# A change to a kernel

A Trainium2 kernel in Tile for eight cores. Each change is traced through the code before it is run; then its result is given, and at the end why.

## The reference

~~~python
import numpy as np
import jax
import jax.numpy as jnp
def _softmax(x, axis=-1):
    return jax.nn.softmax(x, axis=axis)
def _gelu(x):
    return jax.nn.gelu(x, approximate=True)
def _silu(x):
    return jax.nn.silu(x)
def _sigmoid(x):
    return jax.nn.sigmoid(x)
def _layernorm(x, axis=-1, eps=1e-5):
    m = jnp.mean(x, axis=axis, keepdims=True)
    v = jnp.var(x, axis=axis, keepdims=True)
    return (x - m) / jnp.sqrt(v + eps)
def _scatter_add(tgt, idx, src, axis=0):
    return tgt.at[idx].add(src)
def _segment_sum(src, seg, n):
    return jax.ops.segment_sum(src, seg, n)
kernel_name = 'mk_adj_preln_d2_adj_512_4bbcff'
def setup_float32(seed: int = 0):
    np.random.seed(seed)
    _w = jnp.asarray
    def _rec_inputs():
        import jax
        import jax.numpy as jnp
        _gk = jax.random.key(0)
        x = -0.0003929 + 0.9999 * jax.random.normal(jax.random.fold_in(_gk, 1), (128, 128, 512), jnp.float32)
        _w = (1.0 + jnp.arange(128, dtype=jnp.float32)) ** -0.5
        _w = _w / _w.mean()
        _pij = jnp.clip(0.0625 * _w[:, None] * _w[None, :], 0.0, 1.0)
        _a = jax.random.uniform(jax.random.fold_in(_gk, 2), (128, 128)) < _pij
        _a = jnp.logical_or(_a, jnp.eye(128, dtype=bool))
        _af = _a.astype(jnp.float32)
        _af = _af * jax.random.uniform(jax.random.fold_in(_gk, 3), (128, 128), jnp.float32, 0.05, 1)
        adj = _af
        return x, adj
    x, adj = _rec_inputs()
    def _L0_gnn_setup():
        import jax, jax.numpy as jnp
        import numpy as np
        B, N, D, O = (8, 4096, 512, 512)
        key = jax.random.key(0)
        k1, k2, k3, k4 = jax.random.split(key, 4)
        x = jax.random.normal(k1, (B, N, D), dtype=jnp.float32)
        adj = jax.random.uniform(k2, (N, N), dtype=jnp.float32)
        weight = jax.random.normal(k3, (D, O), dtype=jnp.float32) * 0.02
        bias = jax.random.normal(k4, (O,), dtype=jnp.float32) * 0.02
        return {'x': x, 'adj': adj, 'weight': weight, 'bias': bias}
    _L0_gnn_all = _L0_gnn_setup()
    _L0_gnn_in = {k: v for k, v in _L0_gnn_all.items() if k in ('weight', 'bias', )}
    del _L0_gnn_all
    def _L1_gnn_setup():
        import jax, jax.numpy as jnp
        import numpy as np
        B, N, D, H = (16, 1025, 512, 8)
        LN_EPS = 1e-05
        def _make_mask(key, n):
            n_proto = n - 1
            adj = jax.random.bernoulli(key, 0.03, (n_proto, n_proto)).astype(jnp.float32)
            adj = jnp.clip(adj + adj.T + jnp.eye(n_proto, dtype=jnp.float32), 0.0, 1.0)
            mask = jnp.zeros((n, n), dtype=jnp.float32)
            mask = mask.at[0, :].set(1.0).at[:, 0].set(1.0)
            mask = mask.at[1:, 1:].set(adj)
            return mask
        key = jax.random.key(0)
        ks = jax.random.split(key, 7)
        s = 1.0 / np.sqrt(D)
        return {'x': jax.random.normal(ks[0], (B, N, D), dtype=jnp.float32), 'w_qkv': jax.random.uniform(ks[1], (D, 3 * D), dtype=jnp.float32, minval=-s, maxval=s), 'w_proj': jax.random.uniform(ks[2], (D, D), dtype=jnp.float32, minval=-s, maxval=s), 'b_proj': jnp.zeros((D,), dtype=jnp.float32), 'ln_gamma': jnp.ones((D,), dtype=jnp.float32), 'ln_beta': jnp.zeros((D,), dtype=jnp.float32), 'attn_mask': _make_mask(ks[3], N)}
    _L1_gnn_all = _L1_gnn_setup()
    _L1_gnn_in = {k: v for k, v in _L1_gnn_all.items() if k in ('w_qkv', 'w_proj', 'b_proj', 'ln_gamma', 'ln_beta', )}
    del _L1_gnn_all
    return {
        "x": x,
        "adj": adj,
        "L0_gnn_weight": _L0_gnn_in["weight"],
        "L0_gnn_bias": _L0_gnn_in["bias"],
        "L1_gnn_w_qkv": _L1_gnn_in["w_qkv"],
        "L1_gnn_w_proj": _L1_gnn_in["w_proj"],
        "L1_gnn_b_proj": _L1_gnn_in["b_proj"],
        "L1_gnn_ln_gamma": _L1_gnn_in["ln_gamma"],
        "L1_gnn_ln_beta": _L1_gnn_in["ln_beta"],
    }
def reference_float32(x, adj, L0_gnn_weight, L0_gnn_bias, L1_gnn_w_qkv, L1_gnn_w_proj, L1_gnn_b_proj, L1_gnn_ln_gamma, L1_gnn_ln_beta):
    import jax
    import jax.numpy as jnp
    def _L0_gnn_ref(x, adj, weight, bias):
        import jax, jax.numpy as jnp
        import numpy as np
        B, N, D, O = (8, 4096, 512, 512)
        y = jnp.einsum('nm,bmd->bnd', adj, x)
        out = jnp.einsum('bnd,do->bno', y, weight) + bias
        return out
    def _L1_gnn_ref(x, w_qkv, w_proj, b_proj, ln_gamma, ln_beta, attn_mask):
        import jax, jax.numpy as jnp
        import numpy as np
        B, N, D, H = (16, 1025, 512, 8)
        LN_EPS = 1e-05
        def _make_mask(key, n):
            n_proto = n - 1
            adj = jax.random.bernoulli(key, 0.03, (n_proto, n_proto)).astype(jnp.float32)
            adj = jnp.clip(adj + adj.T + jnp.eye(n_proto, dtype=jnp.float32), 0.0, 1.0)
            mask = jnp.zeros((n, n), dtype=jnp.float32)
            mask = mask.at[0, :].set(1.0).at[:, 0].set(1.0)
            mask = mask.at[1:, 1:].set(adj)
            return mask
        b, n, d = x.shape
        hd = d // H
        scale = hd ** (-0.5)
        qkv = (x @ w_qkv).reshape(b, n, 3, H, hd).transpose(2, 0, 3, 1, 4)
        q, k, v = (qkv[0], qkv[1], qkv[2])
        attn = jnp.einsum('bhnd,bhmd->bhnm', q, k) * scale
        attn = jnp.where(attn_mask[None, None] == 0, -jnp.inf, attn)
        attn = jax.nn.softmax(attn, axis=-1)
        o = jnp.einsum('bhnm,bhmd->bhnd', attn, v).transpose(0, 2, 1, 3).reshape(b, n, d)
        o = o @ w_proj + b_proj
        mu = jnp.mean(o, axis=-1, keepdims=True)
        var = jnp.mean(jnp.square(o - mu), axis=-1, keepdims=True)
        ln = (o - mu) * jax.lax.rsqrt(var + LN_EPS) * ln_gamma + ln_beta
        return o + ln
    h = jnp.maximum(_layernorm(x, axis=-1), 0.0)
    x = x + _L0_gnn_ref(h, adj, L0_gnn_weight, L0_gnn_bias)
    h = jnp.maximum(_layernorm(x, axis=-1), 0.0)
    x = x + _L1_gnn_ref(h, L1_gnn_w_qkv, L1_gnn_w_proj, L1_gnn_b_proj, L1_gnn_ln_gamma, L1_gnn_ln_beta, adj)
    return x
def setup_inputs():
    return {k: jnp.asarray(v).astype(jnp.bfloat16) for k, v in setup_float32(0).items()}
def reference(**inputs):
    out = reference_float32(**{k: v.astype(jnp.float32) for k, v in inputs.items()})
    return jax.tree.map(lambda v: v.astype(jnp.bfloat16), out)
~~~

## The kernel

This version passes the check below. Lines that stand in the diff are not repeated here, as marked.

~~~python
import concourse.bass as bass
import concourse.libnrt as libnrt
from concourse import mybir
from concourse.masks import make_identity
F32 = mybir.dt.float32
BF = mybir.dt.bfloat16
AF = mybir.ActivationFunctionType
OP = mybir.AluOpType
AX = mybir.AxisListType
ET = mybir.EngineType
NB = 16
N = 128
D = 512
H = 8
NEG = -1.0e30
# ... lines 16 to 80 stand in the diff
def _route(arm):
    rank = arm.logical % 8
    base = int(arm) - int(arm) % 8
    root = next(k for k in range(base, base + 8) if libnrt.ArmIdentity(k, n=ARMS).logical % 8 == 0)
    mask = libnrt.get_dma_mask_from_physical(int(arm) % 128, root % 128)
    return rank, root % 8, arm.pa.rid, mask
def kernel(tc, ins, outs):
    nc = tc.nc
    x, adj = ins["x"], ins["adj"]
    out = outs[0]
    out_v = out.rearrange("(r b) n d -> b r n d", r=8)
    from contextlib import ExitStack
    with ExitStack() as es:
# ... lines 94 to 99 stand in the diff
        ps_o = es.enter_context(tc.psum_pool(name="ps_o", bufs=1))
        engs = {"A": nc.scalar, "D": nc.vector, "P": nc.gpsimd}
        adj_sb = const.tile([N, N], BF, name="adj_sb")
        nc.scalar.dma_start(out=adj_sb[:], in_=adj[:, :])
        xs = [None] * NB
        def load_x(b, eng):
            t = xin.tile([N, D], BF, name="x_t")
            eng.dma_start(out=t[:], in_=x[b])
            xs[b] = t
# ... lines 109 to 133 stand in the diff
            for k in range(2):
                nc.sync.dma_start(out=wp[j * 64:(j + 1) * 64, 2 * k:2 * k + 2, :], in_=wp_v[j, :, k])
# ... lines 136 to 141 stand in the diff
        ident = const.tile([128, 128], BF, name="ident")
        make_identity(nc, ident[:])
        warm = const.tile([128, 128], BF, name="warm")
        nc.vector.memset(warm[:], 0.0)
        ones = const.tile([1, 128], BF, name="ones")
        nc.vector.memset(ones[:], 1.0)
        mhalf = const.tile([128, 1], F32, name="mhalf")
        nc.vector.memset(mhalf[:], -0.5)
        mask = const.tile([N, N], BF, name="mask")
        vbufs = []
        for i in range(4):
            v = const.tile([N, H, 65], BF, name=f"vb{i}")
            nc.vector.memset(v[:, :, 64:65], 1.0)
            vbufs.append(v)
        adjT = const.tile([N, N], BF, name="adjT")
        gather = nc.dram_tensor("gather", [NB, 7, N, D], BF)
        late = const.tile([N, NL, 7, D], BF, name="late")
        s_ps = ps_s.tile([128, 2, 4, 128], F32, name="s_ps")
        L = [dict() for _ in range(NB)]
# ... lines 161 to 170 stand in the diff
            else:
                engs[e].tensor_copy(out=out, in_=in_)
        def bn(b, key, src, part=""):
            s6 = L[b].get("s6" + key)
            if s6 is None:
                s6 = L[b]["s6" + key] = st.tile([128, 2, 6], F32, name="s6" + key)
            nc.vector.bn_stats(out=s6[:, 1 if part == "b" else 0, :], in_=src)
        def ag(b, key, k=1):
            mv = st.tile([128, 2], F32, name="mv" + key)
            nc.vector.bn_aggr(out=mv[:], in_=L[b]["s6" + key][:, 0:k, :])
            L[b]["mv" + key] = mv
            L[b]["mu" + key] = mv[:, 0:1]
        def ve(b, key, e):
            t = st.tile([128, 1], F32, name="ve" + key)
            engs[e].tensor_scalar(out=t[:], in0=L[b]["mv" + key][:, 1:2], scalar1=EPS, scalar2=None, op0=OP.add)
            L[b]["ve" + key] = t
        def rs(b, key):
            t = st.tile([128, 1], F32, name="rs" + key)
            nc.gpsimd.tensor_tensor(out=t[:], in0=L[b]["ve" + key][:], in1=mhalf[:], op=OP.pow)
            L[b]["rs" + key] = t[:]
        def o_h(b, e):
            h = wB.tile([N, D], BF, name="h")
            nc.vector.tensor_scalar(out=h[:], in0=xs[b][:], scalar1=L[b]["mu1"], scalar2=0.0, op0=OP.subtract, op1=OP.max)
            L[b]["h"] = h
        def o_adjr(b, e):
            adjr = wB.tile([N, N], BF, name="adjr")
            engs[e].tensor_scalar(out=adjr[:], in0=adjT[:], scalar1=L[b]["rs1"], scalar2=1.0, op0=OP.mult, op1=OP.mult)
            L[b]["adjr"] = adjr
        def o_xb(b, e):
            xb = wB.tile([N, D], BF, name="xb")
            engs[e].tensor_tensor(out=xb[:], in0=xs[b][:], in1=b0[:], op=OP.add)
            L[b]["xb"] = xb
        def o_y(b, e):
            h, adjr = L[b]["h"], L[b]["adjr"]
            t = ps.tile([128, D], F32, name="mm")
            for c in range(4):
                nc.tensor.matmul(t[:, c * 128:(c + 1) * 128], lhsT=h[:, c * 128:(c + 1) * 128], rhs=adjr[:], start=True, stop=True)
            L[b]["yp"] = t
        def o_yT(b, e):
# ... lines 210 to 232 stand in the diff
            z = L[b]["z2"]
            t = ps.tile([128, D], BF, name="mm")
            for c in range(4):
                nc.tensor.transpose(t[:, c * 128:(c + 1) * 128], z[:, c * 128:(c + 1) * 128], ident[:])
            L[b]["hTp"] = t
        def o_hT(b, e):
            hT = wB.tile([128, D], BF, name="hT")
            if e == "A":
                nc.scalar.activation(out=hT[:], in_=L[b]["hTp"][:], func=AF.Relu)
            else:
                nc.vector.tensor_scalar(out=hT[:], in0=L[b]["hTp"][:], scalar1=0.0, scalar2=None, op0=OP.max)
            L[b]["hT"] = hT
        def qk(b, i):
            hT = L[b]["hT"]
            t = ps.tile([128, D], F32, name="mm")
            for j in range(4):
                for c in range(4):
                    nc.tensor.matmul(t[:, j * 128:(j + 1) * 128], lhsT=wqkv[i][:, c, j * 128:(j + 1) * 128], rhs=hT[:, c * 128:(c + 1) * 128], start=c == 0, stop=c == 3)
            L[b]["QK"[i]] = t
        def o_qT(b, e):
            o = wB.tile([128, D], BF, name="qT")
            if e == "A":
                nc.scalar.mul(out=o[:], in_=L[b]["Q"][:], mul=0.125)
            else:
                nc.vector.tensor_scalar(out=o[:], in0=L[b]["Q"][:], scalar1=0.125, scalar2=None, op0=OP.mult)
            L[b]["qT"] = o
        def o_kT(b, e):
            o = wB.tile([128, D], BF, name="kT")
            copy(e, o[:], L[b]["K"][:])
            L[b]["kT"] = o
        def o_V(b, e):
            t = ps.tile([128, D], F32, name="mm")
            rows_mm(t[:], L[b]["hT"], wqkv[2], range(4))
            L[b]["vp"] = t
        def o_vb(b, e):
            copy(e, vbufs[b % 4][:, :, 0:64], L[b]["vp"][:].rearrange("p (h d) -> p h d", h=H))
        def o_S(b, e):
            qT, kT = L[b]["qT"], L[b]["kT"]
            if b == 0:
                for e in range(2):
                    nc.tensor.matmul(s_ps[:, e], lhsT=ident[:], rhs=mask[:].unsqueeze(1).to_broadcast([N, 4, N]), start=True, stop=False, skip_group_check=True)
            for j in range(4):
                for e in range(2):
                    nc.tensor.matmul(s_ps[:, e, j, :], lhsT=qT[e * 64:(e + 1) * 64, j * 128:(j + 1) * 128], rhs=kT[e * 64:(e + 1) * 64, j * 128:(j + 1) * 128], start=False, stop=j == 3, skip_group_check=True)
        def o_sd(b, e):
            nc.scalar.copy(out=s_ps[:].rearrange("p e j n -> p (e j) n"), in_=mask[:].unsqueeze(1).to_broadcast([N, 8, N]))
        def js(b, k):
            return (2 * k, 2 * k + 2) if b >= LB else (0, 4)
        def ks(b, k):
            return (k, k + 1) if b >= LB else (0, 2)
        def mx(b, k):
            lo, hi = ks(b, k)
            t = st.tile([128, 2, 4], F32, name=f"negm{k}")
            L[b]["negm", k] = t
            if k == 0:
                L[b]["negm", 1] = t
            nc.vector.tensor_reduce(out=t[:, lo:hi], in_=s_ps[:, lo:hi], axis=AX.X, op=OP.max, negate=True)
        def ex(b, k):
            L[b]["p", k] = wB.tile([128, 4, 128], BF, name=f"p{k}")
            for g in range(4):
                nc.scalar.activation(out=L[b]["p", k][:, g, :], in_=s_ps[:, k, g, :], func=AF.Exp, bias=L[b]["negm", k][:, k, g:g + 1], scale=1.0)
        def tp(b, k):
            if k == 0 or b >= LB:
                t = ps.tile([128, 8, 128], BF, name="mm")
                L[b]["pTp0"] = L[b].get("pTp0", t)
                L[b]["pTp1"] = t
            for g in range(4):
                nc.tensor.transpose(L[b][f"pTp{k}"][:, k * 4 + g, :], L[b]["p", k][:, g, :], ident[:])
        def pT(b, k, e):
            if b >= LB:
                L[b]["pT", k] = t = wB.tile([128, 4, 128], BF, name=f"pTs{k}")
                copy(e, t[:], L[b][f"pTp{k}"][:, k * 4:k * 4 + 4, :])
            else:
                t = wB.tile([128, 8, 128], BF, name="pT")
                copy(e, t[:], L[b]["pTp0"][:])
                L[b]["pT", 0], L[b]["pT", 1] = t[:, 0:4, :], t[:, 4:8, :]
        def av(b, k):
            if k == 0:
                o = ps_o.tile([128, 2, 512], F32, name="o_ps")
                L[b]["ov"] = o[:, :, 0:260].rearrange("p k (g f) -> p k g f", f=65)
            v = vbufs[b % 4]
            for g in range(4):
                nc.tensor.matmul(L[b]["ov"][:, k, g, :], lhsT=L[b]["pT", k][:, g, :], rhs=v[:, 2 * g + k, :], start=True, stop=True)
        def rec(b, k):
            lo, hi = ks(b, k)
            L[b]["r", k] = r = st.tile([128, 2, 4], F32, name=f"r{k}")
            nc.vector.reciprocal(out=r[:, lo:hi], in_=L[b]["ov"][:, lo:hi, :, 64])
        def on(b, k):
            lo, hi = ks(b, k)
            L[b]["on", k] = wB.tile([128, D], BF, name=f"on{k}")
            nc.vector.tensor_tensor(out=L[b]["on", k][:].rearrange("p (k g f) -> p k g f", k=2, f=64)[:, lo:hi], in0=L[b]["ov"][:, lo:hi, :, 0:64],
                                    in1=L[b]["r", k][:, lo:hi].unsqueeze(3).to_broadcast([128, hi - lo, 4, 64]), op=OP.mult)
        def tro(b, k):
            lo, hi = js(b, k)
            L[b]["oTp", k] = ps.tile([128, D], BF, name="mm")
            for c in range(lo, hi):
                nc.tensor.transpose(L[b]["oTp", k][:, c * 128:(c + 1) * 128], L[b]["on", k][:, c * 128:(c + 1) * 128], ident[:])
        def oT(b, k, e):
            lo, hi = js(b, k)
            L[b]["oT", k] = wB.tile([128, D], BF, name=f"oT{k}")
            copy(e, L[b]["oT", k][:, lo * 128:hi * 128], L[b]["oTp", k][:, lo * 128:hi * 128])
        def o_pr0(b, e):
            if b < LB:
                t = ps.tile([128, D], F32, name="mm")
                rows_mm(t[:], L[b]["oT", 0], wp, range(4))
                L[b]["pr"] = [t[:]]
            else:
                L[b]["pr"] = []
# ... lines 341 to 359 stand in the diff
            L[b]["w"] = w
        def o_z3(b, e):
            z = wB.tile([N, D], BF, name="z3")
            nc.vector.tensor_scalar(out=z[:], in0=L[b]["ob"][:], scalar1=L[b]["mu3"], scalar2=L[b]["rs3"], op0=OP.subtract, op1=OP.mult)
# ... lines 364 to 374 stand in the diff
            def send(b, e):
                ot = L[b]["ot"]
                first = not sent
                sent.append(b)
                for arm in tc.SwitchCoreId([ET.Pool, ET.SP], n=ARMS):
                    rank, pid, rid, mask_ = _route(arm)
                    if rank == 0:
                        base = int(arm) - int(arm) % 8
                        inc = 0
                        if first:
                            cc.wait_entry_barrier(synchronizes=[])
                        for k in range(base, base + 8):
                            if k != int(arm):
                                inc += libnrt.get_dma_mask_from_physical(k % 128, int(arm) % 128).bit_count()
                        nc.sync.dma_start(out=out_v[b, 0], in_=ot[:])
                        if b < NB - NL:
                            cc.wait_inc(cc.sems[b], inc, acquire=[gather[b]])
                            nc.sync.dma_start(out=out_v[b, 1:8], in_=gather[b])
                        else:
                            cc.wait_inc(cc.sems[b], inc, acquire=[late[:, b - NB + NL]])
                            nc.sync.dma_start(out=out_v[b, 1:8].rearrange("r n d -> n r d"), in_=late[:, b - NB + NL])
                    else:
# ... lines 397 to 408 stand in the diff
            for k in "123":
# ... lines 410 to 442 stand in the diff
~~~

## The check

Each version is built for the chip and then run in the instruction-level simulator with its race detector on. The run must end, and the outputs must be finite and agree with the reference within bounds. A version can fail by a data race, a semaphore race, a deadlock, NaN or inf, wrong values, a read of memory that it has not written, or a refusal by the build. The simulator fills memory that was never written with NaN and refuses most reads of bytes that still belong to an earlier tile. Tile gives a tile its slot at its first write; tiles of one tag take their slots in the order in which the code first writes them, while other ready work may be reordered; a deadlock over slots is found when the kernel is built.

## Change 1, to the kernel above

~~~diff
--- before.py
+++ after.py
@@ -16,65 +16,66 @@
 EPS = 1e-5
 ARMS = 256
 NL = 2
+F = 4
 LB = 14
 ORDER = """
-    bn1.0.D ag1.0.D ve1.0.D h.0.D rs1.0.P bn1.1.D adjr.0.P xb.0.D xb.1.D y.0.E ag1.1.D ve1.1.D h.1.D yT.0.A rs1.1.P
-    bn1.2.D o1.0.E adjr.1.P bn1.3.D xb.2.P ag1.2.D xb.3.D y.1.E x1.0.D yT.1.A ve1.2.D h.2.D x1b.0.P o1.1.E bn2.0.D ag1.3.D
-    ag2.0.D h.3.D rs1.2.P x1.1.D adjr.2.D ve1.3.D bn2.1.D y.2.E rs1.3.P yT.2.A x1b.1.D ag2.1.D adjr.3.D ve2.0.D o1.2.E
-    bn1.4.D rs2.0.P ve2.1.D ag1.4.D xb.4.P z2.0.D y.3.E h.4.D trh.0.E x1.2.D yT.3.A rs2.1.P hT.0.D o1.3.E ve1.4.D x1b.2.P
-    bn2.2.D z2.1.D K.0.E ag2.2.D x1.3.D rs1.4.P bn1.5.D trh.1.E x1b.3.P V.0.E kT.0.D hT.1.D xb.5.P Q.0.E adjr.4.D vb.0.D
-    ve2.2.D bn1.6.D K.1.E rs2.2.P qT.0.A bn2.3.D xb.6.P S.0.E z2.2.D kT.1.D y.4.E trh.2.E yT.4.A V.1.E ag2.3.D mx0.0.D
-    o1.4.E hT.2.D vb.1.A ve2.3.D bn1.7.D ex0.0.A rs2.3.P K.2.E ag1.5.D x1.4.D xb.7.P ex1.0.A h.5.D tp0.0.E ve1.5.D z2.3.D
-    Q.1.E rs1.5.P bn2.4.D kT.2.A adjr.5.P bn1.8.D sd.1.A tp1.0.E y.5.E qT.1.D xb.8.P trh.3.E yT.5.A pT0.0.D S.1.E hT.3.A
-    ag2.4.D ag1.6.D o1.5.E bn1.9.D h.6.D mx0.1.D K.3.E x1.5.D av0.0.E ex0.1.A av1.0.E V.2.E rec0.0.D ve1.6.D xb.9.P
-    ve2.4.D on0.0.D kT.3.A tp0.1.E bn2.5.D ex1.1.A tro0.0.E rs2.4.P Q.2.E vb.2.D rs1.6.P oT0.0.A ag2.5.D z2.4.D tp1.1.E
-    sd.2.A adjr.6.D Q.3.E ve2.5.D ag1.7.D bn1.10.D rs2.5.P h.7.D pT0.1.A ve1.7.D z2.5.D rs1.7.P ag1.8.D bn1.11.D qT.3.A
-    y.6.E h.8.D pr0.0.E qT.2.A adjr.7.D ve1.8.D ag1.9.D yT.6.A bn1.12.D rs1.8.P S.2.E h.9.D adjr.8.P ob0.0.D av0.1.E
-    av1.1.E y.7.E rec0.1.D y.8.E bn3a.0.D yT.7.A trh.4.E o1.6.E yT.8.A on0.1.D hT.4.A ag3.0.D mx0.2.D tro0.1.E K.4.E
-    oT0.1.A x1.6.D ex0.2.A pr0.1.E ve3.0.D w.0.D rs3.0.P ve1.9.D xb.10.D kT.4.A rs1.9.P trh.5.E bn2.6.D ex1.2.A tp0.2.E
-    x1b.4.P o1.7.E z3.0.D ob0.1.D hT.5.A zg.0.P ag2.6.D tp1.2.E ag1.10.D sd.3.A bn3a.1.D K.5.E x1.7.D adjr.9.P pT0.2.A
-    S.3.E ag3.1.D w.1.P h.10.D ve3.1.D y.9.E fin.0.D kT.5.A mx0.3.D o1.8.E yT.9.A rs3.1.P send.0.P av0.2.E z3.1.D av1.2.E
-    x1b.5.P ex0.3.A Q.4.E x1.8.D zg.1.D xb.11.P V.3.E ex1.3.A rec0.2.D ve2.6.D ve1.10.D on0.2.D bn1.14.D qT.4.A rs2.6.P
-    o1.9.E sd.4.A vb.3.D rs1.10.P fin.1.P tro0.2.E z2.6.D tp0.3.E x1.9.D oT0.2.A S.4.E bn2.7.D tp1.3.E adjr.10.P pr0.2.E
-    send.1.P pT0.3.D xb.12.P ag2.7.D mx0.4.D y.10.E av0.3.E av1.3.E yT.10.A trh.6.E Q.5.E ob0.2.D ex0.4.A hT.6.D w.2.P
-    V.4.E bn3a.2.D qT.5.A rec0.3.D ex1.4.A ag3.2.D ve2.7.D K.6.E on0.3.D x1b.6.P ve3.2.D bn2.8.D vb.4.A tro0.3.E rs3.2.P
-    kT.6.A bn2.9.D o1.10.E rs2.7.P sd.5.A z3.2.D ag2.8.D ag2.9.D zg.2.P tp0.4.E z2.7.D tp1.4.E oT0.3.A x1.10.D S.5.E
-    pT0.4.A ve2.8.D trh.7.E ve2.9.D xb.14.P bn1.13.D pr0.3.E hT.7.D mx0.5.D rs2.8.P K.7.E rs2.9.P ob0.3.D fin.2.P ex0.5.A
-    av0.4.E av1.4.E Q.6.E z2.8.D bn3a.3.D kT.7.A w.3.P trh.8.E rec0.4.D ex1.5.A ag3.3.D z2.9.D V.5.E hT.8.D send.2.P
-    ve3.3.D on0.4.D x1b.7.P qT.6.A K.8.E vb.5.D sd.6.A rs3.3.P ag1.14.D ag1.11.D trh.9.E bn2.10.D kT.8.A tro0.4.E xb.13.P
-    S.6.E z3.3.D hT.9.A ag2.10.D tp0.5.E h.14.D oT0.4.A tp1.5.E h.11.D zg.3.P K.9.E mx0.6.D pr0.4.E fin.3.P pT0.5.D kT.9.A
-    ex0.6.A ve1.11.D ve2.10.D bn1.15.D av0.5.E rs2.10.P av1.5.E Q.7.E ob0.4.D send.3.P ex1.6.A rs1.11.P rec0.5.D bn3a.4.D
-    V.6.E w.4.P qT.7.D sd.7.A tp0.6.E ag3.4.D on0.5.D tp1.6.E Q.8.E ve3.4.D pT0.6.A vb.6.D rs3.4.P adjr.11.D x1b.8.D S.7.E
-    qT.8.A z3.4.D av0.6.E av1.6.E z2.10.D y.11.E zg.4.P mx0.7.D tro0.5.E yT.11.A trh.10.E V.7.E oT0.5.A fin.4.P rec0.6.D
-    hT.10.A ag1.15.D ag1.12.D on0.6.D pr0.5.E ex0.7.A h.15.D send.4.P h.12.D ve1.12.D ag1.13.D K.10.E vb.7.A ve1.14.D
-    rs1.12.P ve1.15.D h.13.D ob0.5.D ex1.7.A rs1.14.P o1.11.E adjr.12.D rs1.15.P bn3a.5.D sd.8.A w.5.P kT.10.D y.12.E
-    tro0.6.E ag3.5.D x1.11.D yT.12.A tp0.7.E adjr.14.P S.8.E oT0.6.A adjr.15.P ve3.5.D x1b.9.D tp1.7.E rs3.5.P ve1.13.D
-    mx0.8.D o1.12.E pT0.7.A rs1.13.P xb.15.P pr0.6.E z3.5.D ex0.8.A x1.12.D zg.5.P adjr.13.D av0.7.E bn2.11.D av1.7.E
-    ex1.8.A y.13.E Q.9.E ob0.6.D fin.5.P yT.13.A ag2.11.D rec0.7.D bn3a.6.D V.8.E sd.9.A on0.7.D send.5.P o1.13.E qT.9.A
-    ag3.6.D w.6.D ve3.6.D vb.8.A ve2.11.D x1b.10.P bn2.12.D S.9.E x1.13.D tro0.7.E rs3.6.P tp0.8.E ag2.12.D oT0.7.A
-    mx0.9.D tp1.8.E rs2.11.P Q.10.E pT0.8.D ex0.9.A pr0.7.E z3.6.D qT.10.D zg.6.P ex1.9.A av0.8.E av1.8.E ob0.7.D V.9.E
-    rec0.8.D bn3a.7.D fin.6.P sd.10.A tp0.9.E on0.8.D tp1.9.E y.14.E vb.9.A V.10.E ag3.7.D send.6.P z2.11.D pT0.9.A
-    ve3.7.D w.7.D rs3.7.P ve2.12.D bn2.13.D S.10.E rs2.12.P yT.14.A av0.9.E z3.7.D av1.9.E trh.11.E ag2.13.D vb.10.D
-    zg.7.P tro0.8.E hT.11.A o1.14.E mx0.10.D oT0.8.A fin.7.P K.11.E x1.14.D ex0.10.A rec0.9.D pr0.8.E z2.12.D send.7.P
-    on0.9.D kT.11.A ex1.10.A x1b.11.D trh.12.E ob0.8.D Q.11.E bn2.14.D hT.12.A tro0.9.E sd.11.A bn3a.8.D K.12.E qT.11.D
-    oT0.9.A tp0.10.E ag2.14.D ag3.8.D kT.12.A w.8.D S.11.E ve3.8.D ve2.14.D x1b.12.P ve2.13.D tp1.10.E mx0.11.D pr0.9.E
-    pT0.10.A rs3.8.P y.15.E ex0.11.A ob0.9.D rs2.13.P av0.10.E av1.10.E Q.12.E rs2.14.P z3.8.D bn3a.9.D yT.15.A zg.8.P
-    V.11.E ex1.11.A rec0.10.D qT.12.D ag3.9.D fin.8.P on0.10.D o1.15.E sd.12.A ve3.9.D vb.11.D rs3.9.P tro0.10.E z2.13.D
-    S.12.E send.8.P oT0.10.A x1.15.D trh.13.E tp0.11.E z3.9.D hT.13.A tp1.11.E mx0.12.D zg.9.P pr0.10.E pT0.11.A bn2.15.D
-    K.13.E ex0.12.A ob0.10.D av0.11.E ag2.15.D av1.11.E ex1.12.A w.9.D w.10.P Q.13.E bn3a.10.D rec0.11.D kT.13.A ag3.10.D
-    V.12.E fin.9.P ve2.15.D on0.11.D qT.13.A ve3.10.D z2.14.D sd.13.A tro0.11.E rs3.10.P vb.12.D trh.14.E tp0.12.E
-    send.9.P oT0.11.A z3.10.D tp1.12.E rs2.15.P S.13.E hT.14.A pT0.12.D zg.10.P pr0.11.E mx0.13.D x1b.13.P K.14.E ob0.11.D
-    ex0.13.A fin.10.P z2.15.D av0.12.E av1.12.E Q.14.E bn3a.11.D ex1.13.A kT.14.D x1b.14.P trh.15.E ag3.11.D V.13.E
-    rec0.12.D qT.14.A ve3.11.D w.11.D sd.14.A on0.12.D rs3.11.P tp0.13.E send.10.P x1b.15.D tp1.13.E hT.15.A z3.11.D
-    tro0.12.E pT0.13.D S.14.E zg.11.P vb.13.A K.15.E oT0.12.A mx0.14.D fin.11.P mx1.14.D ex0.14.A av0.13.E av1.13.E
-    pr0.12.E rec0.13.D on0.13.D kT.15.A send.11.P Q.15.E ex1.14.A ob0.12.D bn3a.12.D w.12.P V.14.E sd.15.A qT.15.D
-    tp0.14.E ag3.12.D vb.14.D S.15.E pT0.14.A tp1.14.E ve3.12.D mx0.15.D rs3.12.P tro0.13.E pT1.14.A av0.14.E V.15.E
-    rec0.14.D oT0.13.A z3.12.D mx1.15.D zg.12.P ex0.15.A av1.14.E pr0.13.E on0.14.D rec1.14.D vb.15.D ex1.15.A fin.12.P
-    tro0.14.E on1.14.D tp0.15.E ob0.13.D tro1.14.E pT0.15.A send.12.P bn3a.13.D oT0.14.A tp1.15.E w.13.P av0.15.E oT1.14.A
-    pr0.14.E rec0.15.D ag3.13.D pT1.15.A on0.15.D pr1.14.E ve3.13.D pr2.14.E rs3.13.P ob0.14.D av1.15.E tro0.15.E ob1.14.D
-    oT0.15.A bn3a.14.D w.14.P pr0.15.E z3.13.D bn3b.14.D zg.13.D ag3.14.D rec1.15.D fin.13.D ve3.14.D on1.15.D send.13.P
-    rs3.14.P tro1.15.E oT1.15.A z3.14.D pr1.15.E zg.14.D pr2.15.E ob0.15.D fin.14.P ob1.15.D bn3a.15.D bn3b.15.D send.14.P
-    w.15.D ag3.15.D ve3.15.D rs3.15.P z3.15.D zg.15.D fin.15.D send.15.P
+    bn1.0.D ag1.0.D ve1.0.D h.0.D rs1.0.P bn1.1.D adjr.0.P pre.0.E ag1.1.D ve1.1.D h.1.D y.0.E rs1.1.P pre.1.E yT.0.D
+    pre.2.E adjr.1.D bn1.2.D o1.0.E bn1.3.D ag1.2.D ag1.3.D bn2.0.D ve1.2.D h.2.D rs1.2.P ag2.0.D ve1.3.D h.3.D rs1.3.P
+    ve2.0.D adjr.2.D rs2.0.P adjr.3.D x1.0.A z2.0.D y.1.E y.2.E yT.1.D yT.2.A x1b.0.D xb.4.P o1.1.E bn1.4.D ag1.4.D o1.2.E
+    ve1.4.D h.4.D rs1.4.P bn2.1.D adjr.4.D x1.1.A ag2.1.D bn2.2.D x1b.1.P trh.0.E ve2.1.D xb.5.D x1.2.A ag2.2.D hT.0.D
+    y.3.E ve2.2.D xb.6.D rs2.1.P Q.0.E yT.3.D rs2.2.P z2.1.D x1b.2.P K.0.E z2.2.D qT.0.D trh.1.E bn1.5.D kT.0.A trh.2.E
+    V.0.E bn1.6.D hT.1.A hT.2.A ag1.5.D bn1.7.D S.0.E vb.0.D Q.1.E mx0.0.D K.1.E qT.1.A ve1.5.D ag1.6.D ex0.0.A ag1.7.D
+    rs1.5.P h.5.D Q.2.E ve1.6.D ve1.7.D h.6.D rs1.6.P kT.1.D adjr.5.P ex1.0.A y.4.E adjr.6.D rs1.7.P h.7.D pre.3.E qT.2.D
+    yT.4.A K.2.E adjr.7.D bn1.8.D sd.1.A bn1.9.D V.1.E kT.2.A ag1.8.D bn1.10.D S.1.E vb.1.D tp0.0.E tp1.0.E mx0.1.D o1.3.E
+    pT0.0.A ve1.8.D ag1.9.D ex0.1.A ag1.10.D rs1.8.P bn2.3.D av0.0.E av1.0.E adjr.8.P rec0.0.D ag2.3.D ve1.9.D x1.3.A
+    on0.0.D ex1.1.A ve2.3.D xb.7.P y.5.E h.8.D tro0.0.E ve1.10.D bn1.11.D V.2.E oT0.0.A h.9.D rs2.3.P ag1.11.D sd.2.A
+    bn1.12.D pr0.0.E x1b.3.P vb.2.D yT.5.A z2.3.D S.2.E rs1.9.P ob0.0.D trh.3.E tp0.1.E mx0.2.D hT.3.A tp1.1.E w.0.P y.6.E
+    pT0.1.A o1.4.E bn3a.0.D rs1.10.P ex0.2.A K.3.E ve1.11.D adjr.9.P ag1.12.D ag3.0.D x1.4.D yT.6.A ve3.0.D h.10.D Q.3.E
+    rs3.0.P bn2.4.D kT.3.A xb.8.P ex1.2.A z3.0.D av0.1.E ag2.4.D av1.1.E ve1.12.D bn1.13.D V.3.E zg.0.P qT.3.A rec0.1.D
+    ve2.4.D ag1.13.D on0.1.D sd.3.A tp0.2.E tp1.2.E rs2.4.P ve1.13.D bn1.14.D y.7.E tro0.1.E vb.3.A x1b.4.P S.3.E fin.0.D
+    oT0.1.A pT0.2.D o1.5.E yT.7.A send.0.P mx0.3.D rs1.11.P pr0.1.E adjr.10.P z2.4.D rs1.12.P ex0.3.A x1.5.D av0.2.E
+    av1.2.E trh.4.E rec0.2.D y.8.E ob0.1.D xb.9.P hT.4.A o1.6.E ex1.3.A on0.2.D w.1.P K.4.E bn3a.1.D yT.8.A bn2.5.D sd.4.A
+    x1b.5.P Q.4.E ag3.1.D x1.6.D kT.4.A ag2.5.D ve3.1.D tp0.3.E bn2.6.D rs3.1.P qT.4.A tp1.3.E V.4.E ve2.5.D xb.10.D
+    pT0.3.A rs2.5.P z3.1.D ag2.6.D adjr.12.D zg.1.P S.4.E ve2.6.D z2.5.D vb.4.A h.11.D av0.3.E av1.3.E mx0.4.D tro0.2.E
+    trh.5.E fin.1.P oT0.2.A y.9.E o1.7.E rec0.3.D hT.5.D ex0.4.A on0.3.D send.1.P pr0.2.E rs2.6.P yT.9.D ex1.4.A x1b.6.P
+    z2.6.D K.5.E ob0.2.D sd.5.A x1.7.D w.2.P Q.5.E bn3a.2.D kT.5.A bn2.7.D x1b.7.P tp0.4.E qT.5.A tp1.4.E V.5.E ag3.2.D
+    xb.11.D pT0.4.A ve3.2.D ag2.7.D h.12.D rs3.2.P ve2.7.D h.13.D S.5.E rs2.7.P vb.5.D av0.4.E av1.4.E adjr.11.P tro0.3.E
+    z3.2.D trh.6.E rec0.4.D oT0.3.A y.10.E mx0.5.D zg.2.P o1.8.E on0.4.D fin.2.P ex0.5.A pr0.3.E hT.6.D z2.7.D K.6.E
+    ex1.5.A yT.10.D send.2.P rs1.13.P ob0.3.D Q.6.E sd.6.A x1.8.D w.3.P bn3a.3.D tp0.5.E kT.6.A tp1.5.E bn2.8.D x1b.8.P
+    qT.6.A V.6.E pT0.5.A ag3.3.D xb.12.D ve3.3.D ag2.8.D S.6.E ag1.14.D rs3.3.P bn1.15.D vb.6.A tro0.4.E adjr.13.P z3.3.D
+    av0.5.E av1.5.E oT0.4.A trh.7.E ve2.8.D mx0.6.D zg.3.P y.11.E o1.9.E yT.11.A rec0.5.D rs2.8.P hT.7.D ex0.6.A pr0.4.E
+    fin.3.D on0.5.D send.3.P ex1.6.A K.7.E z2.8.D ob0.4.D x1.9.D sd.7.A Q.7.E w.4.D x1b.9.P bn3a.4.D tp0.6.E qT.7.A
+    tp1.6.E kT.7.D V.7.E pT0.6.A ag3.4.D bn2.9.D S.7.E vb.7.A ve3.4.D xb.13.D rs3.4.P av0.6.E av1.6.E ag2.9.D mx0.7.D
+    tro0.5.E trh.8.E oT0.5.A y.12.E o1.10.E hT.8.A z3.4.D ex0.7.A rec0.6.D ve2.9.D zg.4.P yT.12.D pr0.5.E on0.6.D ex1.7.A
+    fin.4.P x1.10.D K.8.E ob0.5.D sd.8.A Q.8.E send.4.P bn2.10.D rs2.9.P kT.8.A w.5.D x1b.10.P tp0.7.E bn3a.5.D qT.8.A
+    tp1.7.E V.8.E ag2.10.D pT0.7.A z2.9.D xb.14.P ag3.5.D ve2.10.D h.14.D ve3.5.D S.8.E ve1.14.D ag1.15.D vb.8.D av0.7.E
+    rs3.5.P av1.7.E tro0.6.E mx0.8.D trh.9.E rs1.14.P oT0.6.A y.13.E o1.11.E rs2.10.P hT.9.A z3.5.D ex0.8.A rec0.7.D
+    zg.5.D pr0.6.E on0.7.D fin.5.P yT.13.A z2.10.D K.9.E ex1.8.A adjr.14.D ob0.6.D x1.11.D w.6.P Q.9.E sd.9.A bn3a.6.D
+    bn2.11.D send.5.P tp0.8.E kT.9.A tp1.8.E xb.15.P V.9.E ag3.6.D qT.9.D ve3.6.D ag2.11.D pT0.8.D rs3.6.P S.9.E vb.9.A
+    ve2.11.D tro0.7.E x1b.11.D rs2.11.P av0.8.E z3.6.D av1.8.E oT0.7.A trh.10.E rec0.8.D y.14.E mx0.9.D zg.6.P hT.10.A
+    o1.12.E on0.8.D fin.6.P ex0.9.A pr0.7.E z2.11.D yT.14.D K.10.E ex1.9.A send.6.P ob0.7.D x1.12.D Q.10.E w.7.P sd.10.A
+    bn3a.7.D tp0.9.E kT.10.A bn2.12.D x1b.12.P tp1.9.E V.10.E qT.10.A ag3.7.D pT0.9.D ve3.7.D ag2.12.D h.15.D S.10.E
+    rs3.7.P vb.10.A ve2.12.D ve1.15.D av0.9.E rs1.15.P av1.9.E mx0.10.D tro0.8.E trh.11.E rs2.12.P oT0.8.A o1.13.E
+    adjr.15.P hT.11.A z3.7.D rec0.9.D ex0.10.A z2.12.D zg.7.P pr0.8.E on0.9.D x1.13.D ex1.10.A K.11.E fin.7.D ob0.8.D
+    send.7.P Q.11.E sd.11.A bn2.13.D w.8.P bn3a.8.D kT.11.A tp0.10.E tp1.10.E qT.11.A ag2.13.D V.11.E x1b.13.P ag3.8.D
+    pT0.10.D ve3.8.D ve2.13.D S.11.E rs3.8.P vb.11.D av0.10.E av1.10.E rs2.13.P tro0.9.E z3.8.D trh.12.E rec0.10.D oT0.9.A
+    mx0.11.D zg.8.P y.15.E o1.14.E hT.12.A on0.10.D fin.8.P ex0.11.A pr0.9.E yT.15.D z2.13.D K.12.E ex1.11.A send.8.P
+    ob0.9.D x1.14.D Q.12.E sd.12.A w.9.D x1b.14.P bn3a.9.D tp0.11.E kT.12.A tp1.11.E bn2.14.D qT.12.A V.12.E pT0.11.A
+    ag3.9.D ag2.14.D ve3.9.D ve2.14.D rs3.9.P S.12.E vb.12.D rs2.14.P tro0.10.E av0.11.E z3.9.D av1.11.E oT0.10.A trh.13.E
+    mx0.12.D zg.9.P o1.15.E hT.13.A rec0.11.D pr0.10.E z2.14.D ex0.12.A fin.9.P on0.11.D x1.15.D K.13.E ex1.12.A send.9.P
+    ob0.10.D x1b.15.P Q.13.E bn2.15.D sd.13.A w.10.D tp0.12.E bn3a.10.D qT.13.A tp1.12.E V.13.E kT.13.D ag3.10.D ag2.15.D
+    pT0.12.D S.13.E vb.13.A tro0.11.E ve3.10.D ve2.15.D mx0.13.D rs3.10.P av0.12.E av1.12.E oT0.11.A trh.14.E rs2.15.P
+    hT.14.A pr0.11.E z3.10.D ex0.13.A rec0.12.D z2.15.D zg.10.P on0.12.D Q.14.E ex1.13.A ob0.11.D fin.10.P tp0.13.E
+    qT.14.D K.14.E sd.14.A bn3a.11.D w.11.P tp1.13.E kT.14.D tro0.12.E pT0.13.A trh.15.E send.10.P ag3.11.D S.14.E hT.15.D
+    ve3.11.D oT0.12.A Q.15.E rs3.11.P mx0.14.D z3.11.D ex0.14.A mx1.14.D pr0.12.E zg.11.P qT.15.D ex1.14.A av0.13.E
+    av1.13.E ob0.12.D K.15.E fin.11.P rec0.13.D bn3a.12.D sd.15.A V.14.E w.12.P on0.13.D kT.15.A ag3.12.D ve3.12.D
+    tro0.13.E send.11.P vb.14.D S.15.E rs3.12.P oT0.13.A tp0.14.E mx0.15.D tp1.14.E pr0.13.E z3.12.D ex0.15.A pT0.14.D
+    zg.12.D V.15.E ob0.13.D pT1.14.A fin.12.P mx1.15.D av0.14.E av1.14.E vb.15.A tp0.15.E rec0.14.D w.13.P bn3a.13.D
+    ex1.15.A on0.14.D ag3.13.D send.12.P rec1.14.D tro0.14.E ve3.13.D pT0.15.A on1.14.D tp1.15.E rs3.13.P oT0.14.D
+    tro1.14.E pT1.15.A av0.15.E z3.13.D pr0.14.E oT1.14.A rec0.15.D zg.13.D on0.15.D pr1.14.E pr2.14.E fin.13.D av1.15.E
+    tro0.15.E bn3a.14.D send.13.P oT0.15.A bn3b.14.D ob0.14.A rec1.15.D ag3.14.D ob1.14.A on1.15.D pr0.15.E ve3.14.D
+    w.14.D rs3.14.P zg.14.D tro1.15.E oT1.15.A fin.14.D pr1.15.E pr2.15.E bn3a.15.D send.14.P bn3b.15.D ob0.15.A ag3.15.D
+    ob1.15.A ve3.15.D rs3.15.P w.15.D zg.15.D fin.15.D send.15.P
 """
 def input_shard_spec():
     return {"x": (("core_a", "core_b", "hbm"), None, None)}
@@ -94,6 +95,7 @@
         const = es.enter_context(tc.sbuf_pool(name="const", bufs=1))
         xin = es.enter_context(tc.sbuf_pool(name="xin", bufs=NB))
         wB = es.enter_context(tc.sbuf_pool(name="wB", bufs=4))
+        w6 = es.enter_context(tc.sbuf_pool(name="w6", bufs=6))
         st = es.enter_context(tc.sbuf_pool(name="st", bufs=8))
         ps = es.enter_context(tc.psum_pool(name="ps", bufs=4))
         ps_s = es.enter_context(tc.psum_pool(name="ps_s", bufs=1))
@@ -109,25 +111,25 @@
         load_x(0, nc.sync)
         w_sb = const.tile([128, 4, D], BF, name="w_sb")
         row_keys = ["L0_gnn_bias", "L1_gnn_ln_beta", "L1_gnn_b_proj", "L1_gnn_ln_gamma"]
-        rows1 = [const.tile([1, D], BF, name=f"row1_{i}") for i in range(2)]
+        rows1 = {i: const.tile([1, D], BF, name=f"row1_{i}") for i in (0, 2)}
         rows = [const.tile([128, D], BF, name=f"row_{i}") for i in range(4)]
+        def load_row1(i):
+            nc.sync.dma_start(out=rows1[i][:], in_=ins[row_keys[i]][:].unsqueeze(0))
         def load_row(i):
-            src = ins[row_keys[i]][:].unsqueeze(0)
-            if i < 2:
-                nc.sync.dma_start(out=rows1[i][:], in_=src)
-            else:
-                nc.sync.dma_start(out=rows[i][:], in_=src.to_broadcast([128, D]))
+            nc.sync.dma_start(out=rows[i][:], in_=ins[row_keys[i]][:].unsqueeze(0).to_broadcast([128, D]))
         wqkv = [const.tile([128, 4, D], BF, name=f"wqkv{i}") for i in range(3)]
         wq_v = ins["L1_gnn_w_qkv"].rearrange("(c p) o -> p c o", p=128)
         wp = const.tile([128, 4, D], BF, name="wp")
-        load_row(0)
+        load_row1(0)
         load_x(1, nc.sync)
         nc.sync.dma_start(out=w_sb[:], in_=ins["L0_gnn_weight"].rearrange("(c p) o -> p c o", p=128))
-        load_row(1)
         load_x(2, nc.sync)
         load_x(3, nc.sync)
         for i in range(3):
             nc.sync.dma_start(out=wqkv[i][:], in_=wq_v[:, :, i * D:(i + 1) * D])
+            if i == 1:
+                load_row(0)
+        load_row(1)
         load_x(4, nc.sync)
         wp_v = ins["L1_gnn_w_proj"].rearrange("(c j k d) o -> j d k c o", j=2, k=2, d=64)
         for j in range(2):
@@ -136,6 +138,7 @@
         load_x(5, nc.sync)
         load_row(2)
         load_row(3)
+        load_row1(2)
         for b in range(6, NB):
             load_x(b, nc.sync)
         b0, bet, bp, gam = rows
@@ -161,10 +164,6 @@
         def warm_pe(k):
             for _ in range(k):
                 nc.tensor.matmul(s_ps[:, 0], lhsT=warm[:], rhs=warm[:].unsqueeze(1).to_broadcast([128, 4, 128]), start=True, stop=True)
-        def bcast_row(i, eng):
-            t = ps.tile([128, D], F32, name="mm")
-            nc.tensor.matmul(t[:], lhsT=ones[:], rhs=rows1[i][:], start=True, stop=True)
-            copy(eng, rows[i][:], t[:])
         def copy(e, out, in_):
             if e == "A":
                 nc.scalar.copy(out=out, in_=in_)
@@ -210,23 +209,31 @@
             yT = wB.tile([128, D], BF, name="yT")
             copy(e, yT[:], L[b]["yp"][:])
             L[b]["yT"] = yT
-        def rows_mm(out, lhsT, w, cs, lo=0, hi=D):
+        def rows_mm(out, lhsT, w, cs, lo=0, hi=D, first=True):
             for c in cs:
-                nc.tensor.matmul(out, lhsT=lhsT[:, c * 128:(c + 1) * 128], rhs=w[:, c, lo:hi], start=c == 0, stop=c == 3)
+                nc.tensor.matmul(out, lhsT=lhsT[:, c * 128:(c + 1) * 128], rhs=w[:, c, lo:hi], start=first and c == 0, stop=c == 3)
+        def o_pre(b, e):
+            t = ps.tile([128, D], F32, name="mm")
+            nc.tensor.matmul(t[:], lhsT=ident[:], rhs=xs[b][:], start=True, stop=False)
+            nc.tensor.matmul(t[:], lhsT=ones[:], rhs=rows1[0][:], start=False, stop=False)
+            L[b]["o1"] = t
         def o_o1(b, e):
-            t = ps.tile([128, D], F32, name="mm")
-            rows_mm(t[:], L[b]["yT"], w_sb, range(4))
-            L[b]["o1"] = t
+            if b >= F:
+                L[b]["o1"] = ps.tile([128, D], F32, name="mm")
+            rows_mm(L[b]["o1"][:], L[b]["yT"], w_sb, range(4), first=b >= F)
         def o_x1(b, e):
-            x1 = wB.tile([N, D], BF, name="x1")
-            nc.vector.tensor_tensor(out=x1[:], in0=L[b]["o1"][:], in1=L[b]["xb"][:], op=OP.add)
+            x1 = w6.tile([N, D], BF, name="x1")
+            if b < F:
+                copy(e, x1[:], L[b]["o1"][:])
+            else:
+                nc.vector.tensor_tensor(out=x1[:], in0=L[b]["o1"][:], in1=L[b]["xb"][:], op=OP.add)
             L[b]["x1"] = x1
         def o_z2(b, e):
             z = wB.tile([N, D], BF, name="z2")
             nc.vector.tensor_scalar(out=z[:], in0=L[b]["x1"][:], scalar1=L[b]["mu2"], scalar2=L[b]["rs2"], op0=OP.subtract, op1=OP.mult)
             L[b]["z2"] = z
         def o_x1b(b, e):
-            t = wB.tile([N, D], BF, name="x1b")
+            t = w6.tile([N, D], BF, name="x1b")
             engs[e].tensor_tensor(out=t[:], in0=L[b]["x1"][:], in1=bet[:], op=OP.add)
             L[b]["x1b"] = t
         def o_trh(b, e):
@@ -341,19 +348,22 @@
                 for k in range(2):
                     t = ps.tile([128, D], F32, name="mm")
                     L[b]["pr"].append(t[:, 0:256])
-                    rows_mm(L[b]["pr"][k], L[b]["oT", 0], wp, (0, 1), k * 256, k * 256 + 256)
+                    nc.tensor.matmul(L[b]["pr"][k], lhsT=ones[:], rhs=rows1[2][:, k * 256:k * 256 + 256], start=True, stop=False)
+                    rows_mm(L[b]["pr"][k], L[b]["oT", 0], wp, (0, 1), k * 256, k * 256 + 256, first=False)
         def pr(b, k):
             rows_mm(L[b]["pr"][k], L[b]["oT", 1], wp, (2, 3), k * 256, k * 256 + 256)
         def half(b, k):
             return (k * 256, k * 256 + 256) if b >= LB else (0, D)
-        def o_ob(b, k):
+        def o_ob(b, k, e):
             lo, hi = half(b, k)
             if k == 0:
                 L[b]["ob"] = wB.tile([N, D], BF, name="ob")
-            nc.vector.tensor_tensor(out=L[b]["ob"][:, lo:hi], in0=L[b]["pr"][k], in1=bp[:, lo:hi], op=OP.add)
+            if b >= LB:
+                copy(e, L[b]["ob"][:, lo:hi], L[b]["pr"][k])
+            else:
+                nc.vector.tensor_tensor(out=L[b]["ob"][:], in0=L[b]["pr"][0], in1=bp[:], op=OP.add)
         def bn3(b, k):
-            lo, hi = half(b, k)
-            bn(b, "3", L[b]["ob"][:, lo:hi], "ab"[k])
+            bn(b, "3", L[b]["pr"][k] if b >= LB else L[b]["ob"][:], "ab"[k])
         def o_w(b, e):
             w = wB.tile([N, D], BF, name="w")
             engs[e].tensor_tensor(out=w[:], in0=L[b]["ob"][:], in1=L[b]["x1b"][:], op=OP.add)
@@ -364,11 +374,18 @@
             L[b]["z3"] = z
         def o_zg(b, e):
             zg = wB.tile([N, D], BF, name="zg")
+            if b >= LB:
+                nc.vector.scalar_tensor_tensor(out=zg[:], in0=L[b]["ob"][:], scalar=L[b]["mu3"], in1=gam[:], op0=OP.subtract, op1=OP.mult)
+                L[b]["zg"] = zg
+                return
             engs[e].tensor_tensor(out=zg[:], in0=L[b]["z3"][:], in1=gam[:], op=OP.mult)
             L[b]["zg"] = zg
         def o_fin(b, e):
             ot = wB.tile([N, D], BF, name="ot")
-            engs[e].tensor_tensor(out=ot[:], in0=L[b]["zg"][:], in1=L[b]["w"][:], op=OP.add)
+            if b >= LB:
+                nc.vector.scalar_tensor_tensor(out=ot[:], in0=L[b]["zg"][:], scalar=L[b]["rs3"], in1=L[b]["w"][:], op0=OP.mult, op1=OP.add)
+            else:
+                engs[e].tensor_tensor(out=ot[:], in0=L[b]["zg"][:], in1=L[b]["w"][:], op=OP.add)
             L[b]["ot"] = ot
         with tc.collective(replica_groups=[list(range(8))], shared_outs=[gather[:, :, :, :], late[:]], sems=NB) as cc:
             sent = []
@@ -397,12 +414,12 @@
                         dst = gather[b, rank - 1] if b < NB - NL else late[:, b - NB + NL, rank - 1]
                         cc.remote_dma(dst, ot[:], remote_sem=cc.sems[b], pid=pid, routing_id=rid, dma_engine_mask=mask_)
             OPS = {
-                "bn1": lambda b, e: bn(b, "1", xs[b][:]), "bn2": lambda b, e: bn(b, "2", L[b]["x1"][:]),
+                "bn1": lambda b, e: bn(b, "1", xs[b][:]), "bn2": lambda b, e: bn(b, "2", L[b]["o1"][:] if b < F else L[b]["x1"][:]),
                 "bn3a": lambda b, e: bn3(b, 0), "bn3b": lambda b, e: bn3(b, 1),
                 "ag1": lambda b, e: ag(b, "1"), "ag2": lambda b, e: ag(b, "2"), "ag3": lambda b, e: ag(b, "3", 2 if b >= LB else 1),
                 "Q": lambda b, e: qk(b, 0), "K": lambda b, e: qk(b, 1),
                 "pr1": lambda b, e: pr(b, 0), "pr2": lambda b, e: pr(b, 1), "pr0": o_pr0,
-                "h": o_h, "adjr": o_adjr, "xb": o_xb, "y": o_y, "yT": o_yT, "o1": o_o1, "x1": o_x1, "z2": o_z2, "x1b": o_x1b,
+                "h": o_h, "adjr": o_adjr, "xb": o_xb, "y": o_y, "pre": o_pre, "yT": o_yT, "o1": o_o1, "x1": o_x1, "z2": o_z2, "x1b": o_x1b,
                 "trh": o_trh, "hT": o_hT, "qT": o_qT, "kT": o_kT, "V": o_V, "vb": o_vb, "sd": o_sd, "S": o_S, "w": o_w,
                 "z3": o_z3, "zg": o_zg, "fin": o_fin, "send": send,
             }
@@ -410,33 +427,22 @@
                 OPS["ve" + k] = lambda b, e, k=k: ve(b, k, e)
                 OPS["rs" + k] = lambda b, e, k=k: rs(b, k)
             for k in range(2):
-                for f, nm in ((mx, "mx"), (ex, "ex"), (tp, "tp"), (av, "av"), (rec, "rec"), (on, "on"), (tro, "tro"), (o_ob, "ob")):
+                for f, nm in ((mx, "mx"), (ex, "ex"), (tp, "tp"), (av, "av"), (rec, "rec"), (on, "on"), (tro, "tro")):
                     OPS[nm + str(k)] = lambda b, e, f=f, k=k: f(b, k)
-                for f, nm in ((pT, "pT"), (oT, "oT")):
+                for f, nm in ((pT, "pT"), (oT, "oT"), (o_ob, "ob")):
                     OPS[nm + str(k)] = lambda b, e, f=f, k=k: f(b, k, e)
-            KEEP = {'av0': 2, 'av1': 3, 'tro1': 2}
+            KEEP = {("av0", 15): 2, ("av1", 15): 3, ("tro1", 15): 2, ("o1", 0): 1, ("o1", 1): 2, ("y", 2): 2, ("o1", 2): 2, ("o1", 3): 1, ("Q", 0): 1}
             with tc.manual_schedule(engines={ET.PE, ET.Activation, ET.DVE, ET.Pool}):
                 warm_pe(5)
                 adjT_ps = ps.tile([128, D], BF, name="mm")
                 nc.tensor.transpose(adjT_ps[:, 0:N], adj_sb[:], ident[:])
                 nc.scalar.copy(out=adjT[:], in_=adjT_ps[:, 0:N])
-                bcast_row(0, "A")
                 warm_pe(3)
                 for tok in ORDER.split():
                     name, b, e = tok.split(".")
                     b = int(b)
-                    if name == "y" and b == 0:
-                        warm_pe(0)
-                    if name == "o1" and b == 0:
-                        warm_pe(1)
-                    if name == "trh" and b == 0:
-                        warm_pe(0)
-                    if name == "Q" and b == 0:
-                        warm_pe(0)
-                    if b == NB - 1 and name in KEEP:
-                        warm_pe(KEEP[name])
+                    if (name, b) in KEEP:
+                        warm_pe(KEEP[name, b])
                     OPS[name](b, e)
                     if name == "h" and b == 1:
                         nc.vector.tensor_scalar(out=mask[:], in0=adj_sb[:], scalar1=0.0, scalar2=NEG, op0=OP.is_equal, op1=OP.mult)
-                    if name == "yT" and b == 0:
-                        bcast_row(1, "A")
~~~

### Trace

1. Hunks in order.
- Constants: `F = 4`; `ORDER` is rewritten, with a new token `pre` and no `xb`.0 to `xb`.3. This touches every tag's order and the persistent PSUM tile `s_ps`.
- Pools: `w6` with six slots, for `x1` and `x1b`.
- Loads: `rows1` becomes a dict over 0 and 2; rows 0 and 1 now arrive by broadcast DMA; `bcast_row` goes.
- `o_pre`, `o_o1`, `o_x1`: for b < 4 the residual and the bias are accumulated in a `mm` bank.
- `o_pr0`, `o_ob`, `bn3`: for b >= 14 the projection bias goes through the PE, and statistics are read from PSUM.
- `o_zg`, `o_fin`: fused forms for b >= 14.
- `OPS`: `bn2` reads PSUM for b < 4; `ob` takes an engine.
- `KEEP`: keyed by (name, b), with `warm_pe` calls at o1.0 to o1.3, y.2, Q.0 and three sites of batch 15.

2. Loads. `pre` reads `rows1[0]`, written by `load_row1(0)`, and `ones` and `ident`, written at setup. `pr0` for 14 and 15 reads `rows1[2]`, written by `load_row1(2)`; index 2 is `L1_gnn_b_proj`, the row that `bp` holds. `b0`, `bet` are now written by DMAs into `rows[0]`, `rows[1]`. Every read has a writer of that name.

3. `pre` and `o1`. For b = 0, `ident` with start=True writes 512 columns, the `ones` row adds the bias, then `rows_mm(..., first=b >= F)` passes first=False, so all four matmuls add, and c == 3 stops. The Trainium skill on PSUM says a start clears only its own bank's bits, and each `mm` tile fills one bank. For b = 4, first=True gives the usual start at c == 0. Each b < 4 has its `pre` before its `o1`. This closes on the `first and c == 0` expression.

4. Could the longer-lived `pre` tiles exhaust the four `mm` slots? Allocations run: adjT_ps, pre.0, y.0, pre.1, pre.2. adjT_ps is freed by the copy before pre.2. At y.1, yT.0 has freed y.0's slot; at y.2, bn2.0 and x1.0 have freed pre.0's. Live then: pre.1, pre.2, y.1, y.2, four exactly. yT.1 and yT.2 follow without needing another PE tile, then o1.1 and o1.2 reuse their tiles. At V.0 the live tiles are trh.1, trh.2, V.0. At pre.3: Q.2, y.4, pre.3. At tp0.0 pre.3 and the new tile are live, K.2 and V.1 having their readers earlier.
In the tail, pr0.14 takes two tiles beside tro1.14 (three live), and both are freed by `ob0.14` and `ob1.14` before pr0.15. No cycle appears.

5. SBUF tags. `xb` has four slots: xb.4 to xb.7 are live until x1.4, and xb.8 comes after x1.4; xb.9 follows x1.5. `adjr`.12 is written before `adjr`.11, with 9, 10 and 12 live, then 10, 12, 11 after y.9. `h`.10 to `h`.13 are four live before y.10, which needs none beyond them. `x1b`.15 comes with 10 to 14 live, six in `w6`. These fit.

6. Batches 14 and 15. `pr0` starts each half with the `ones` matmul, start=True over 256 columns of its own bank, then adds c = 0, 1, and `pr` adds 2, 3. `bn3` on VectorE and `copy("A", ...)` both read the bank; Tile serializes two engines on a bank, so no collision. `zg` = (ob - mu3) * gam and `fin` = zg * rs3 + w equal the old product; z3.14 and z3.15 are not in `ORDER` and nothing reads them. Operands are SBUF tiles on VectorE with one pointer scalar. Legal.

7. `warm_pe`. Its line is `nc.tensor.matmul(s_ps[:, 0], lhsT=warm[:], ..., start=True, stop=True)`, with `warm` zero: 512 columns of bank 0 of `s_ps`, the scores of heads k = 0, are overwritten by 0. It is harmless only when no live scores are there. At o1.0, y.2, o1.1, o1.2 and Q.0, S.0 has not been traced, and S.0 starts both banks afresh with the mask. For batch 15, ex0.15 and ex1.15 stand before av0.15. Those close.

8. What of `("o1", 3): 1`? The tokens read `S.1.E vb.1.D tp0.0.E tp1.0.E mx0.1.D o1.3.E` and, on the next line, `pT0.0.A ve1.8.D ag1.9.D ex0.1.A`. So o1.3 lies between mx0.1 and ex0.1. The loop runs `warm_pe(KEEP[name, b])` before `OPS`.
Sequence: sd.1 puts the mask in `s_ps`; S.1 adds the scores; mx0.1 reads both banks into `negm0`; the warm matmul writes zeros over `s_ps[:, 0]`; ex0.1 reads `s_ps[:, 0, g, :]` with that bias.

9. Can the order save it? Tile follows the code's accesses: the warm write waits for mx0.1's read, and ex0.1's read waits for the warm write, because it is traced later. `s_ps` is one tile made once, so no slot change separates them. The result is ordered, so no race report, and the bytes are written, so no NaN.

10. Effect. For k = 0 of batch 1, ex0.1 yields exp(0 - max) at all 128 columns, the masked ones too. The max is a modest score, since the diagonal is unmasked, so the values are finite. `av0.1` with the ones column normalizes to a uniform average of V over all nodes, where the reference weighs only neighbours of a sparse adjacency. Four of eight heads are wrong in local batch 1 on each core, then projected and passed through a layernorm that scales the result to unit size. The error is far above bf16 rounding. k = 1 reads bank 1, untouched, and stays right. sd.2 later rewrites both banks, with bits set by the warm matmul, so batch 2 is sound.

11. Weighing. Slots, new operands, the `pre` accumulation and the fused tail show no fault. The warm-up at o1.3 destroys live scores on every schedule, quietly and finitely. The forecast is wrong values from batch 1's even-half heads.

Verdict before the run: it gives wrong values (chance of passing: 4 in 100).

### Result

The version gave wrong values.

~~~text
AssertionError: relative error 4.096966e-02 > 2e-2
assert 0.04096966386814879 < 0.02
~~~

## Trying a fix

Step 8 found it: `("o1", 3): 1` zeroes `s_ps[:, 0]` between mx0.1 and ex0.1, the likely source of relative error 4.096966e-02 against the bound 2e-2. That warm-up has to go; re-keying it after ex0.1 would make the PE wait on ScalarE's read.

~~~diff
--- before.py
+++ after.py
@@ -432,5 +432,5 @@
                 for f, nm in ((pT, "pT"), (oT, "oT"), (o_ob, "ob")):
                     OPS[nm + str(k)] = lambda b, e, f=f, k=k: f(b, k, e)
-            KEEP = {("av0", 15): 2, ("av1", 15): 3, ("tro1", 15): 2, ("o1", 0): 1, ("o1", 1): 2, ("y", 2): 2, ("o1", 2): 2, ("o1", 3): 1, ("Q", 0): 1}
+            KEEP = {("av0", 15): 2, ("av1", 15): 3, ("tro1", 15): 2, ("o1", 0): 1, ("o1", 1): 2, ("y", 2): 2, ("o1", 2): 2, ("Q", 0): 1}
             with tc.manual_schedule(engines={ET.PE, ET.Activation, ET.DVE, ET.Pool}):
                 warm_pe(5)
~~~

Scores of batch 1 now survive from S.1 to ex0.1. The eight remaining keys stand before S.0 or after ex1.15, so none meets live scores. The accumulate bits stay set from S.0, so S.1 still adds to the mask of sd.1. No tile or slot changes. The remaining risk is a second value fault in the `pre` sums or the fused tail, hidden under the first; the algebra of both holds. Chance of passing: 94 in 100.

The patched version passed the check.

The run confirms that dropping the `("o1", 3)` entry brings the values within the bound; the patched version was not run on a chip. The patch cures the fault and gives up one dummy matmul of the change. The other eight entries stay as they were, and none needs mending. The remark on re-keying the warm-up after `ex0.1` was tried by no run.

## Why change 1 failed

The deciding rule is in the code's trace order and on the Trainium skill's page on PSUM: a start matmul overwrites its output whatever a later reader still needs, and Tile orders the accesses without restoring the data. Before the change, the calls of `warm_pe` that issued anything stood ahead of S.0 or behind `ex1.15`, where no scores were live. A chip would be harmed too, since the same instruction order overwrites the same bank.

The trace in hindsight. The forecast was right, and by the true cause. Steps 7 and 8 decided it, by asking when scores are live and by placing the warm-up between `mx0.1` and `ex0.1`.

One clause in step 10 is false: "sd.2 later rewrites both banks, with bits set by the warm matmul". The warm matmul at o1.3 writes `s_ps[:, 0]` only; the bits of `s_ps[:, 1]` were set by batch 0's start matmul in `o_S`. The conclusion on batch 2 stands.

The patched version keeps every other line of the change and passes, so for the simulator the whole of the `mm` slots, the `w6` and `wB` order, the `pre` accumulation and the PSUM reads of batches 14 and 15 is within the bounds; no run tested any of these alone.

To carry over. When dummy matmuls write into a buffer that also holds real data, place each call in the issue order and check that it falls before the first write of the real data or after its last reader. For batch 1 the first write is the mask that `sd.1` copies in, and the last reader of bank 0 is the Exp and not the maximum.
